# A change to a kernel

A Trainium2 kernel in Tile for eight cores. Each change is traced through the code before it is run; then its result is given, and at the end why.

## The inputs

From the reference program:

~~~python
kernel_name = 'mk_seq_postln_d1_jaxref_r8_549e9b'
_drawn_inputs = setup_float32
def setup_float32(seed: int=0):
    np.random.seed(seed)
    _w = jnp.asarray
    def _L0_attn_setup():
        import jax, jax.numpy as jnp
        import numpy as np
        HEAD_NUM = 16
        NEG_BIG = 1000000.0
        key = jax.random.key(0)
        ks = jax.random.split(key, 5)
        E = 128
        B, S = (1, 512)
        x = jax.random.normal(ks[0], (B, S, E), dtype=jnp.float32)
        W1 = jax.random.normal(ks[1], (E, 3 * E), dtype=jnp.float32) * (1.0 / np.sqrt(E))
        b1 = jax.random.normal(ks[2], (3 * E,), dtype=jnp.float32) * 0.02
        Wp = jax.random.normal(ks[3], (E, E), dtype=jnp.float32) * (1.0 / np.sqrt(E))
        bp = jax.random.normal(ks[4], (E,), dtype=jnp.float32) * 0.02
        return {'x': x, 'W1': W1, 'b1': b1, 'Wp': Wp, 'bp': bp}
    _L0_attn_in = _L0_attn_setup()
    def _L0_ffn_setup():
        import jax, jax.numpy as jnp
        import numpy as np
        DIM = 128
        def _reference_tuple_inner(x, W_r, W_k, W_v, mu_r, mu_k):
            B, T, C = x.shape
            x_prev = jnp.concatenate([jnp.zeros((B, 1, C), x.dtype), x[:, :-1, :]], axis=1)
            xr = mu_r * x + (1.0 - mu_r) * x_prev
            xk = mu_k * x + (1.0 - mu_k) * x_prev
            r = jax.nn.sigmoid(jnp.einsum('btc,dc->btd', xr, W_r))
            k = jnp.einsum('btc,dc->btd', xk, W_k)
            k_act = jnp.square(jax.nn.relu(k))
            out = r * jnp.einsum('btc,dc->btd', k_act, W_v)
            new_state = x[:, -1, :]
            return (out, new_state)
        key = jax.random.key(0)
        ks = jax.random.split(key, 6)
        B, T, C = (8, 256, DIM)
        x = jax.random.normal(ks[0], (B, T, C), dtype=jnp.float32)
        s = 1.0 / np.sqrt(C)
        W_r = jax.random.uniform(ks[1], (C, C), jnp.float32, -s, s)
        W_k = jax.random.uniform(ks[2], (C, C), jnp.float32, -s, s)
        W_v = jax.random.uniform(ks[3], (C, C), jnp.float32, -s, s)
        mu_r = jax.random.uniform(ks[4], (C,), jnp.float32)
        mu_k = jax.random.uniform(ks[5], (C,), jnp.float32)
        return {'x': x, 'W_r': W_r, 'W_k': W_k, 'W_v': W_v, 'mu_r': mu_r, 'mu_k': mu_k}
    _L0_ffn_in = _L0_ffn_setup()
    _d = {'L0_attn_x': _L0_attn_in['x'], 'L0_attn_W1': _L0_attn_in['W1'], 'L0_attn_b1': _L0_attn_in['b1'], 'L0_attn_Wp': _L0_attn_in['Wp'], 'L0_attn_bp': _L0_attn_in['bp'], 'L0_ffn_W_r': _L0_ffn_in['W_r'], 'L0_ffn_W_k': _L0_ffn_in['W_k'], 'L0_ffn_W_v': _L0_ffn_in['W_v'], 'L0_ffn_mu_r': _L0_ffn_in['mu_r'], 'L0_ffn_mu_k': _L0_ffn_in['mu_k']}
    _x0 = _d['L0_attn_x']
    _d['L0_attn_x'] = jax.random.normal(jax.random.fold_in(jax.random.key(0), 1), (16, 512, 128), dtype=_x0.dtype)
    del _x0
    return _d
def setup_float32(seed=0):
    import zlib
    import numpy as np
    out = dict(_drawn_inputs(seed))
    spreads = {}
    factors = {'L0_attn_b1': 3.065, 'L0_attn_bp': 2.784, 'L0_ffn_W_r': 3.182, 'L0_ffn_mu_r': 6.298}
    for name, (base, spread) in spreads.items():
        noise = np.random.default_rng([zlib.crc32(name.encode()), seed]).standard_normal(out[name].shape)
        drawn = base * np.exp(spread * noise) if base else spread * noise
        out[name] = jnp.asarray(drawn.astype(out[name].dtype))
    for name, factor in factors.items():
        out[name] = (out[name] * factor).astype(out[name].dtype)
    return out
def setup_inputs():
    return {k: jnp.asarray(v).astype(jnp.bfloat16) for k, v in setup_float32(0).items()}
~~~

## The kernel

This version passes the check below.

~~~python
import concourse.bass as bass
from concourse import mybir
BF = mybir.dt.bfloat16
F32 = mybir.dt.float32
ALU = mybir.AluOpType
ACT = mybir.ActivationFunctionType
PSUM = bass.MemoryType.PSUM
def input_shard_spec():
    return {"L0_attn_x": (("core_a", "core_b", "hbm"), None, None)}
def kernel(tc, ins, outs):
    nc = tc.nc
    x, W1, b1 = ins["L0_attn_x"], ins["L0_attn_W1"], ins["L0_attn_b1"]
    Wp, bp = ins["L0_attn_Wp"], ins["L0_attn_bp"]
    W_r, W_k, W_v = ins["L0_ffn_W_r"], ins["L0_ffn_W_k"], ins["L0_ffn_W_v"]
    mu_r, mu_k = ins["L0_ffn_mu_r"], ins["L0_ffn_mu_k"]
    out = outs[0]
    out_v = out[:, :, :].rearrange("(r b) (t p) f -> b t p r f", b=2, p=128)
    B, T, NB, H = 2, 512, 4, 16
    E = mybir.EngineType
    ENG = {E.PE, E.Activation, E.DVE, E.Pool}
    SCALE = float(8.0 ** -0.5)
    EPS = 1e-5
    with (
        tc.tile_pool(name="const", bufs=1) as cp,
        tc.tile_pool(name="work", bufs=3) as wp,
        tc.tile_pool(name="probs", bufs=6) as prp,
        tc.tile_pool(name="ps_s", bufs=2, space=PSUM) as ps_s,
        tc.tile_pool(name="ps_pv", bufs=2, space=PSUM) as ps_pv,
        tc.tile_pool(name="ps_t", bufs=2, space=PSUM) as ps_t,
    ):
        x_tok = cp.tile([128, B, NB, 128], BF, name="x_tok")
        xv = x[:, :, :].rearrange("b (t p) e -> b p t e", p=128)
        w1 = cp.tile([128, H, 3, 8], BF, name="w1")
        nc.sync.dma_start(out=x_tok[:, 0, 0], in_=xv[0][:, 0])
        nc.scalar.dma_start(out=w1[:].rearrange("p h s d -> p (h s d)"), in_=W1[:, :])
        b1_row = cp.tile([1, 3, H, 8], BF, name="b1_row")
        for s in range(3):
            nc.scalar.dma_start(out=b1_row[:, s], in_=b1[None, :].rearrange("o (h s d) -> o s h d", s=3, d=8)[:, s])
        nc.sync.dma_start(out=x_tok[:, 0, 1:4], in_=xv[0][:, 1:4])
        nc.sync.dma_start(out=x_tok[:, 1], in_=xv[1])
        wp_sb = cp.tile([128, 128], BF, name="wp_sb")
        nc.sync.dma_start(out=wp_sb[:], in_=Wp[:, :])
        bp_row = cp.tile([1, 128], BF, name="bp_row")
        nc.sync.dma_start(out=bp_row[:], in_=bp[None, :])
        wf_raw = cp.tile([128, 3, 128], BF, name="wf_raw")
        for k, w in enumerate((W_r, W_k, W_v)):
            nc.sync.dma_start(out=wf_raw[:, k], in_=w[:, :])
        mu_col = cp.tile([128, 2], BF, name="mu_col")
        nc.sync.dma_start(out=mu_col[:, 0:1], in_=mu_r[:, None])
        nc.sync.dma_start(out=mu_col[:, 1:2], in_=mu_k[:, None])
        ones_row = cp.tile([1, 128], BF, name="ones_row")
        nc.vector.memset(ones_row[:], 1.0)
        warm = cp.tile([1, 1], F32, name="warm")
        nc.scalar.activation(warm[:], ones_row[:, 0:1], ACT.Exp)
        ident = cp.tile([128, 128], BF, name="ident")
        nc.gpsimd.memset(ident[:], 1.0)
        nc.gpsimd.affine_select(ident[:], ident[:], pattern=[[-1, 128]], compare_op=ALU.is_equal,
                                fill=0.0, base=0, channel_multiplier=1)
        hm = cp.tile([128, 4], F32, name="hm")
        hb = cp.tile([128, 16], BF, name="hb")
        nc.gpsimd.memset(hb[:], 1.0)
        nc.gpsimd.affine_select(hb[:], hb[:], pattern=[[-8, 16]], compare_op=ALU.is_ge,
                                fill=0.0, base=0, channel_multiplier=1)
        nc.gpsimd.affine_select(hb[:], hb[:], pattern=[[8, 16]], compare_op=ALU.is_ge,
                                fill=0.0, base=7, channel_multiplier=-1)
        nc.vector.tensor_reduce(out=hm[:], in_=hb[:].rearrange("p (g i) -> p i g", i=4),
                                axis=mybir.AxisListType.X, op=ALU.add)
        nhalf = cp.tile([128, 2], F32, name="nhalf")
        nc.vector.memset(nhalf[:], -0.5)
        mk = cp.tile([128, 192], BF, name="mk")
        nc.gpsimd.memset(mk[:], 1.0)
        nc.gpsimd.affine_select(mk[0:64, 0:64], mk[0:64, 0:64], pattern=[[1, 64]], compare_op=ALU.is_ge,
                                fill=0.0, base=0, channel_multiplier=-1)
        nc.gpsimd.affine_select(mk[64:128, 0:64], mk[64:128, 0:64], pattern=[[1, 64]], compare_op=ALU.is_ge,
                                fill=0.0, base=0, channel_multiplier=-1)
        nc.gpsimd.affine_select(mk[64:128, 64:128], mk[64:128, 64:128], pattern=[[1, 64]], compare_op=ALU.is_ge,
                                fill=0.0, base=0, channel_multiplier=-1)
        nc.gpsimd.affine_select(mk[0:64, 128:192], mk[0:64, 128:192], pattern=[[1, 64]], compare_op=ALU.is_ge,
                                fill=0.0, base=0, channel_multiplier=-1)
        xT = cp.tile([128, B, T], BF, name="xT")
        qd = cp.tile([128, B, T], BF, name="qd")
        kT = cp.tile([128, B, T], BF, name="kT")
        qz = cp.tile([128, B, NB, 4, 128], BF, name="qz")
        vt = cp.tile([128, B, NB, H, 9], BF, name="vt")
        vr = cp.tile([128, B, NB, 8, 9], BF, name="vr")
        vc = cp.tile([128, B, NB, 8, 18], BF, name="vc")
        bias_c = cp.tile([128, 3], F32, name="bias_c")
        x1T = cp.tile([128, B, T + 2], BF, name="x1T")
        nc.gpsimd.memset(vt[:, :, :, :, 8:9], 1.0)
        nc.gpsimd.memset(vr[:, :, :, :, 8:9], 1.0)
        nc.gpsimd.memset(vc[:], 0.0)
        nc.gpsimd.memset(vc[0:64, :, :, :, 8:9], 1.0)
        nc.gpsimd.memset(vc[64:128, :, :, :, 17:18], 1.0)
        nc.gpsimd.memset(x1T[:, :, 0:2], 0.0)
        wq = cp.tile([128, 128], BF, name="wq")
        wk = cp.tile([128, 128], BF, name="wk")
        def prep(b, t0, t1, q_on_act):
            n, lo = t1 - t0, t0 * 128
            w = n * 128
            hi = lo + w
            ps_x = ps_t.tile([128, 1024], BF, name="ps_x", tag="t")
            for t in range(n):
                nc.tensor.transpose(ps_x[:, t * 128:(t + 1) * 128], x_tok[:, b, t0 + t], ident[:])
            nc.vector.tensor_copy(xT[:, b, lo:hi], ps_x[:, 0:w])
            yield
            ps_q = ps_t.tile([128, 512], F32, name="ps_q", tag="t")
            nc.tensor.matmul(ps_q[:, 0:w], wq[:], xT[:, b, lo:hi], start=True, stop=True)
            if q_on_act:
                nc.scalar.activation(qd[:, b, lo:hi], ps_q[:, 0:w], ACT.Identity, bias=bias_c[:, 0:1])
            else:
                nc.vector.tensor_scalar(qd[:, b, lo:hi], ps_q[:, 0:w], bias_c[:, 0:1], None, op0=ALU.add)
            ps_k = ps_t.tile([128, 512], F32, name="ps_k", tag="t")
            nc.tensor.matmul(ps_k[:, 0:w], wk[:], xT[:, b, lo:hi], start=True, stop=True)
            nc.vector.tensor_scalar(kT[:, b, lo:hi], ps_k[:, 0:w], bias_c[:, 1:2], None, op0=ALU.add)
            yield
            for i in range(4):
                nc.vector.tensor_scalar(qz[:, b, t0:t1, i, :], qd[:, b, lo:hi].rearrange("p (t q) -> p t q", q=128),
                                        hm[:, i:i + 1], None, op0=ALU.mult)
            yield
            ps_v = ps_t.tile([128, 4, H, 8], F32, name="ps_v", tag="t")
            ps_r = ps_t.tile([128, 4, 8, 8], F32, name="ps_r", tag="t")
            wv = w1[:, :, 2, :]
            wvo = w1[:].rearrange("p (j two) s d -> p j two s d", two=2)[:, :, 1, 2, :]
            for t in range(n):
                o = lo + t * 128
                nc.tensor.matmul(ps_v[:, t], xT[:, b, o:o + 128], wv, start=True, stop=True)
                nc.tensor.matmul(ps_r[0:64, t], xT[:, b, o + 64:o + 128], wvo, start=True, stop=True)
                nc.tensor.matmul(ps_r[64:128, t], xT[:, b, o:o + 64], wvo, start=True, stop=True)
            nc.vector.tensor_copy(vt[:, b, t0:t1, :, 0:8], ps_v[:, 0:n])
            nc.vector.tensor_copy(vr[:, b, t0:t1, :, 0:8], ps_r[:, 0:n])
            ev = vt[:, b, t0:t1].rearrange("p t (j two) d -> p t j two d", two=2)[:, :, :, 0, 0:8]
            for t in range(n):
                nc.gpsimd.tensor_copy(vc[0:64, b, t0 + t, :, 0:8], ev[0:64, t])
                nc.gpsimd.tensor_copy(vc[64:128, b, t0 + t, :, 9:17], vr[64:128, b, t0 + t, :, 0:8])
            yield
        bp2 = cp.tile([1, 128], BF, name="bp2")
        mu_f = cp.tile([128, 2, 2], F32, name="mu_f")
        wmix = cp.tile([128, 2, 2, 128], BF, name="wmix")
        wv_t = cp.tile([128, 128], BF, name="wv_t")
        def weights():
            bv_c = cp.tile([128, 1], BF, name="bv_c")
            nc.vector.tensor_copy(bv_c[:], bias_c[:, 2:3])
            ps_bp = ps_t.tile([128, 512], F32, name="ps_bp", tag="t")
            nc.tensor.matmul(ps_bp[0:1, 0:128], bv_c[:], wp_sb[:], start=True, stop=False)
            nc.tensor.matmul(ps_bp[0:1, 0:128], ones_row[:, 0:1], bp_row[:], start=False, stop=True)
            nc.vector.tensor_copy(bp2[:], ps_bp[0:1, 0:128])
            nc.vector.tensor_copy(mu_f[:, :, 0], mu_col[:])
            nc.vector.tensor_scalar(mu_f[:, :, 1], mu_col[:], -1.0, 1.0, op0=ALU.mult, op1=ALU.add)
            yield
            ps_w = ps_t.tile([128, 1024], BF, name="ps_w", tag="t")
            for k in range(3):
                nc.tensor.transpose(ps_w[:, k * 128:(k + 1) * 128], wf_raw[:, k], ident[:])
            for k in range(2):
                for c in range(2):
                    nc.vector.tensor_scalar(wmix[:, k, c], ps_w[:, k * 128:(k + 1) * 128], mu_f[:, k, c:c + 1], None,
                                            op0=ALU.mult)
            nc.vector.tensor_scalar(wv_t[:], ps_w[:, 256:384], 0.5, None, op0=ALU.mult)
            yield
        every = [[cp.tile([128, 8, 128], BF, name=f"ev{b}{t}") for t in range(NB)] for b in range(B)]
        def scores(slot):
            b, qb, kb, gp = slot
            s = ps_s.tile([128, 2, 512], F32, name="s", tag="s")
            k0 = kb * 128
            if kb < qb:
                for gg in range(2):
                    r = slice(32 * (2 * gp + gg), 32 * (2 * gp + gg) + 32)
                    nc.tensor.matmul(s[:, gg], kT[r, b, k0:k0 + 128], qz[r, b, qb], start=True, stop=True)
                return s
            for gg in range(2):
                r = slice(32 * (2 * gp + gg), 32 * (2 * gp + gg) + 32)
                qi = qz[r, b, qb].rearrange("p (pr two) q -> p two pr q", two=2)
                sv = s[:, gg, 0:384].rearrange("p (pr c) -> p pr c", c=192)
                kf, kl = kT[r, b, k0:k0 + 64], kT[r, b, k0 + 64:k0 + 128]
                nc.tensor.matmul(sv[0:64, :, 0:128], kf, qi[:, 0], start=True, stop=True)
                nc.tensor.matmul(sv[64:128, :, 64:128], kl, qi[:, 0, :, 64:128], start=True, stop=True)
                nc.tensor.matmul(sv[0:64, :, 128:192], kl, qi[:, 1, :, 64:128], start=True, stop=True)
                nc.tensor.matmul(sv[64:128, :, 0:64], kf, qi[:, 1, :, 0:64], start=True, stop=True)
                nc.tensor.matmul(sv[64:128, :, 128:192], kf, qi[:, 1, :, 64:128], start=True, stop=True)
            return s
        def expo(slot, s):
            b, qb, kb, gp = slot
            p = prp.tile([128, 2, 512], BF, name="p", tag="p")
            if kb < qb:
                nc.scalar.activation(p[:], s[:], ACT.Exp, scale=SCALE)
            else:
                nc.scalar.activation(p[:, :, 0:384], s[:, :, 0:384], ACT.Exp, scale=SCALE)
                pv4 = p[:, :, 0:384].rearrange("p g (pr c) -> p g pr c", c=192)
                nc.vector.tensor_tensor(pv4, pv4, mk[:].unsqueeze(1).unsqueeze(1).broadcast_to([128, 2, 2, 192]),
                                        ALU.mult)
            return p
        pvs = {}
        def pvmm(slot, p):
            b, qb, kb, gp = slot
            first = kb == qb and gp == 0
            last = gp == 1 and kb == (qb - 1 if qb else 0)
            if first:
                pvs[b, qb] = ps_pv.tile([128, 512], F32, name="pv", tag="pv")
            pv = pvs[b, qb]
            if kb < qb:
                for gg in range(2):
                    for i in range(4):
                        h = 4 * (2 * gp + gg) + i
                        nc.tensor.matmul(pv[:, h * 9:(h + 1) * 9], p[:, gg, i * 128:(i + 1) * 128], vt[:, b, kb, h],
                                         start=False, stop=last, skip_group_check=True)
            else:
                for gg in range(2):
                    for pr in range(2):
                        j = 2 * (2 * gp + gg) + pr
                        c = gg, pr * 192
                        st = first and gg == 0 and pr == 0
                        o = j * 18
                        nc.tensor.matmul(pv[0:64, o:o + 18], p[:, gg, c[1]:c[1] + 64], vc[:, b, kb, j],
                                         start=st, stop=last, skip_group_check=True)
                        nc.tensor.matmul(pv[64:128, o:o + 9], p[:, gg, c[1] + 64:c[1] + 128], vt[:, b, kb, 2 * j],
                                         start=st, stop=last, skip_group_check=True)
                        nc.tensor.matmul(pv[64:128, o + 9:o + 18], p[:, gg, c[1] + 128:c[1] + 192], vr[:, b, kb, j],
                                         start=False, stop=last, skip_group_check=True)
            return last
        def ln_stats(src, tag):
            st = wp.tile([128, 6], F32, name="st", tag="st" + tag)
            nc.vector.bn_stats(st[:], src)
            mv = wp.tile([128, 2], F32, name="mv", tag="mv" + tag)
            nc.vector.bn_aggr(mv[:], st[:])
            ve = wp.tile([128, 1], F32, name="ve", tag="ve" + tag)
            nc.vector.tensor_scalar(ve[:], mv[:, 1:2], EPS, None, op0=ALU.add)
            rs = wp.tile([128, 1], F32, name="rs", tag="rs" + tag)
            nc.gpsimd.tensor_tensor(rs[:], ve[:], nhalf[:, 0:1], ALU.pow)
            return mv, rs
        def tail(cc, b, qb):
            pv3 = pvs[b, qb][:, 0:144].rearrange("p (h d) -> p h d", d=9)
            rec = wp.tile([128, H], F32, name="rec", tag="rec")
            nc.vector.reciprocal(rec[:], pv3[:, :, 8])
            a = wp.tile([128, H, 8], BF, name="a", tag="a")
            nc.vector.tensor_tensor(a[:], pv3[:, :, 0:8], rec[:].unsqueeze(2).broadcast_to([128, H, 8]), ALU.mult)
            yield
            ps_a = ps_t.tile([128, 1024], BF, name="ps_a", tag="t")
            nc.tensor.transpose(ps_a[:, 0:128], a[:].rearrange("p h d -> p (h d)"), ident[:])
            aT = wp.tile([128, 128], BF, name="aT", tag="aT")
            nc.vector.tensor_copy(aT[:], ps_a[:, 0:128])
            yield
            ps1 = ps_t.tile([128, 512], F32, name="ps1", tag="t")
            nc.tensor.matmul(ps1[:, 0:128], xT[:, b, qb * 128:(qb + 1) * 128], ident[:], start=True, stop=False)
            nc.tensor.matmul(ps1[:, 0:128], ones_row[:], bp2[:], start=False, stop=False)
            nc.tensor.matmul(ps1[:, 0:128], aT[:], wp_sb[:], start=False, stop=True)
            mv, rs = ln_stats(ps1[:, 0:128], "1")
            yield
            x1 = wp.tile([128, 128], BF, name="x1", tag="x1")
            nc.vector.tensor_scalar(x1[:], ps1[:, 0:128], mv[:, 0:1], rs[:], op0=ALU.subtract, op1=ALU.mult)
            yield
            ps_x1 = ps_t.tile([128, 1024], BF, name="ps_x1", tag="t")
            nc.tensor.transpose(ps_x1[:, 0:128], x1[:], ident[:])
            o = 2 + qb * 128
            nc.vector.tensor_copy(x1T[:, b, o:o + 128], ps_x1[:, 0:128])
            yield
            cur, prev = x1T[:, b, o:o + 128], x1T[:, b, o - 1:o + 127]
            ps2 = ps_t.tile([128, 512], F32, name="ps2", tag="t")
            nc.tensor.matmul(ps2[:, 0:128], wmix[:, 1, 0], cur, start=True, stop=False)
            nc.tensor.matmul(ps2[:, 0:128], wmix[:, 1, 1], prev, start=False, stop=True)
            nc.tensor.matmul(ps2[:, 128:256], cur, wmix[:, 0, 0], start=True, stop=False)
            nc.tensor.matmul(ps2[:, 128:256], prev, wmix[:, 0, 1], start=False, stop=True)
            kr = wp.tile([128, 128], BF, name="kr", tag="kr")
            nc.vector.tensor_scalar(kr[:], ps2[:, 0:128], 0.0, None, op0=ALU.max)
            th = wp.tile([128, 128], BF, name="th", tag="th")
            nc.scalar.activation(th[:], ps2[:, 128:256], ACT.Tanh, scale=0.5)
            ka = wp.tile([128, 128], BF, name="ka", tag="ka")
            nc.vector.tensor_tensor(ka[:], kr[:], kr[:], ALU.mult)
            yield
            ps3 = ps_t.tile([128, 512], F32, name="ps3", tag="t")
            nc.tensor.matmul(ps3[:, 0:128], ka[:], wv_t[:], start=True, stop=True)
            u = wp.tile([128, 128], F32, name="u", tag="u")
            nc.vector.scalar_tensor_tensor(u[:], th[:], 1.0, ps3[:, 0:128], op0=ALU.add, op1=ALU.mult)
            s2 = wp.tile([128, 128], F32, name="s2", tag="s2")
            nc.vector.tensor_tensor(s2[:], u[:], x1[:], ALU.add)
            mv, rs = ln_stats(s2[:], "2")
            yield
            y = wp.tile([128, 128], BF, name="y", tag="y", bufs=8)
            nc.vector.tensor_scalar(y[:], s2[:], mv[:, 0:1], rs[:], op0=ALU.subtract, op1=ALU.mult)
            ev = every[b][qb]
            k = qb * 2 + b
            cc.remote_dma_broadcast_einops(ev[:], y[:], remote_sem=cc.sems[k], repeat="R p f -> S p R f")
            cc.wait_inc(cc.sems[k], 16, acquire=[ev[:]])
            nc.sync.dma_start(out=out_v[b][qb], in_=ev[:])
            yield
        def drain(gen):
            for _ in gen:
                pass
        ps_b = ps_t.tile([128, 512], F32, name="ps_b", tag="t")
        for s in range(3):
            nc.tensor.matmul(ps_b[:, s:s + 1], b1_row[:, s].rearrange("p h d -> p (h d)"), ones_row[:, 0:1], start=True, stop=True)
        nc.vector.tensor_copy(bias_c[:], ps_b[:, 0:3])
        nc.vector.tensor_copy(wq[:].rearrange("p (h d) -> p h d", d=8), w1[:, :, 0, :])
        nc.scalar.copy(wk[:].rearrange("p (h d) -> p h d", d=8), w1[:, :, 1, :])
        drain(prep(0, 0, 1, True))
        order = [(0, 0), (0, 1), (1, 0), (1, 1), (0, 2), (1, 2), (0, 3), (1, 3)]
        slots = [(b, qb, kb, gp) for b, qb in order for kb in [qb] + list(range(qb)) for gp in range(2)]
        before = {1: [(prep(0, 1, 4, False), 99)], 3: [(prep(1, 0, 4, False), 99)], 4: [(weights(), 1)]}
        with tc.collective(replica_groups=[list(range(8))], sems=8,
                           shared_outs=[e[:] for row in every for e in row]) as cc:
            with tc.manual_schedule(engines=ENG):
                S, P = {0: scores(slots[0])}, {}
                running = []
                lag = 2
                n = len(slots)
                for i in range(n + lag):
                    for gen, steps in before.get(i, []):
                        drain(gen)
                    if i + 1 < n:
                        S[i + 1] = scores(slots[i + 1])
                    if i < n:
                        P[i] = expo(slots[i], S.pop(i))
                    if i >= lag:
                        j = i - lag
                        if pvmm(slots[j], P.pop(j)):
                            running.append(tail(cc, *slots[j][0:2]))
                    for gen in list(running):
                        if next(gen, 0) == 0:
                            running.remove(gen)
                while running:
                    for gen in list(running):
                        if next(gen, 0) == 0:
                            running.remove(gen)
~~~

## The check

Each version is built for the chip and then run in the instruction-level simulator with its race detector on. The run must end, and the outputs must be finite and agree with the reference within bounds. A version can fail by a data race, a semaphore race, a deadlock, NaN or inf, wrong values, a read of memory that it has not written, or a refusal by the build. The simulator fills memory that was never written with NaN and refuses most reads of bytes that still belong to an earlier tile. Tile gives a tile its slot at its first write; tiles of one tag take their slots in the order in which the code first writes them, while other ready work may be reordered; a deadlock over slots is found when the kernel is built.

## Change 1, to the kernel above

~~~diff
--- before.py
+++ after.py
@@ -28,16 +28,16 @@
         tc.tile_pool(name="ps_pv", bufs=2, space=PSUM) as ps_pv,
         tc.tile_pool(name="ps_t", bufs=2, space=PSUM) as ps_t,
     ):
-        x_tok = cp.tile([128, B, NB, 128], BF, name="x_tok")
-        xv = x[:, :, :].rearrange("b (t p) e -> b p t e", p=128)
+        x_tok = cp.tile([128, NB, B, 128], BF, name="x_tok")
+        xv = x[:, :, :].rearrange("b (t p) e -> t p b e", p=128)
         w1 = cp.tile([128, H, 3, 8], BF, name="w1")
-        nc.sync.dma_start(out=x_tok[:, 0, 0], in_=xv[0][:, 0])
+        nc.sync.dma_start(out=x_tok[:, 0], in_=xv[0])
         nc.scalar.dma_start(out=w1[:].rearrange("p h s d -> p (h s d)"), in_=W1[:, :])
         b1_row = cp.tile([1, 3, H, 8], BF, name="b1_row")
         for s in range(3):
             nc.scalar.dma_start(out=b1_row[:, s], in_=b1[None, :].rearrange("o (h s d) -> o s h d", s=3, d=8)[:, s])
-        nc.sync.dma_start(out=x_tok[:, 0, 1:4], in_=xv[0][:, 1:4])
-        nc.sync.dma_start(out=x_tok[:, 1], in_=xv[1])
+        for t in range(1, NB):
+            nc.sync.dma_start(out=x_tok[:, t], in_=xv[t])
         wp_sb = cp.tile([128, 128], BF, name="wp_sb")
         nc.sync.dma_start(out=wp_sb[:], in_=Wp[:, :])
         bp_row = cp.tile([1, 128], BF, name="bp_row")
@@ -67,71 +67,42 @@
                                 axis=mybir.AxisListType.X, op=ALU.add)
         nhalf = cp.tile([128, 2], F32, name="nhalf")
         nc.vector.memset(nhalf[:], -0.5)
-        mk = cp.tile([128, 192], BF, name="mk")
-        nc.gpsimd.memset(mk[:], 1.0)
-        nc.gpsimd.affine_select(mk[0:64, 0:64], mk[0:64, 0:64], pattern=[[1, 64]], compare_op=ALU.is_ge,
-                                fill=0.0, base=0, channel_multiplier=-1)
-        nc.gpsimd.affine_select(mk[64:128, 0:64], mk[64:128, 0:64], pattern=[[1, 64]], compare_op=ALU.is_ge,
-                                fill=0.0, base=0, channel_multiplier=-1)
-        nc.gpsimd.affine_select(mk[64:128, 64:128], mk[64:128, 64:128], pattern=[[1, 64]], compare_op=ALU.is_ge,
-                                fill=0.0, base=0, channel_multiplier=-1)
-        nc.gpsimd.affine_select(mk[0:64, 128:192], mk[0:64, 128:192], pattern=[[1, 64]], compare_op=ALU.is_ge,
-                                fill=0.0, base=0, channel_multiplier=-1)
         xT = cp.tile([128, B, T], BF, name="xT")
         qd = cp.tile([128, B, T], BF, name="qd")
         kT = cp.tile([128, B, T], BF, name="kT")
         qz = cp.tile([128, B, NB, 4, 128], BF, name="qz")
         vt = cp.tile([128, B, NB, H, 9], BF, name="vt")
-        vr = cp.tile([128, B, NB, 8, 9], BF, name="vr")
-        vc = cp.tile([128, B, NB, 8, 18], BF, name="vc")
         bias_c = cp.tile([128, 3], F32, name="bias_c")
         x1T = cp.tile([128, B, T + 2], BF, name="x1T")
         nc.gpsimd.memset(vt[:, :, :, :, 8:9], 1.0)
-        nc.gpsimd.memset(vr[:, :, :, :, 8:9], 1.0)
-        nc.gpsimd.memset(vc[:], 0.0)
-        nc.gpsimd.memset(vc[0:64, :, :, :, 8:9], 1.0)
-        nc.gpsimd.memset(vc[64:128, :, :, :, 17:18], 1.0)
         nc.gpsimd.memset(x1T[:, :, 0:2], 0.0)
         wq = cp.tile([128, 128], BF, name="wq")
         wk = cp.tile([128, 128], BF, name="wk")
-        def prep(b, t0, t1, q_on_act):
-            n, lo = t1 - t0, t0 * 128
-            w = n * 128
-            hi = lo + w
+        def prep(t, on_act):
+            lo, hi = t * 128, t * 128 + 128
             ps_x = ps_t.tile([128, 1024], BF, name="ps_x", tag="t")
-            for t in range(n):
-                nc.tensor.transpose(ps_x[:, t * 128:(t + 1) * 128], x_tok[:, b, t0 + t], ident[:])
-            nc.vector.tensor_copy(xT[:, b, lo:hi], ps_x[:, 0:w])
-            yield
-            ps_q = ps_t.tile([128, 512], F32, name="ps_q", tag="t")
-            nc.tensor.matmul(ps_q[:, 0:w], wq[:], xT[:, b, lo:hi], start=True, stop=True)
-            if q_on_act:
-                nc.scalar.activation(qd[:, b, lo:hi], ps_q[:, 0:w], ACT.Identity, bias=bias_c[:, 0:1])
+            for b in range(B):
+                nc.tensor.transpose(ps_x[:, b * 128:(b + 1) * 128], x_tok[:, t, b], ident[:])
+            px = ps_x[:, 0:256].rearrange("p (b q) -> p b q", b=B)
+            xs, qs, ks = xT[:, :, lo:hi], qd[:, :, lo:hi], kT[:, :, lo:hi]
+            nc.vector.tensor_copy(xs, px)
+            yield
+            ps_qk = ps_t.tile([128, 2, B, 128], F32, name="ps_qk", tag="t")
+            nc.tensor.matmul(ps_qk[:, 0], wq[:], xs, start=True, stop=True)
+            nc.tensor.matmul(ps_qk[:, 1], wk[:], xs, start=True, stop=True)
+            nc.vector.tensor_scalar(qs, ps_qk[:, 0], bias_c[:, 0:1], None, op0=ALU.add)
+            if on_act:
+                nc.scalar.activation(ks, ps_qk[:, 1], ACT.Identity, bias=bias_c[:, 1:2])
             else:
-                nc.vector.tensor_scalar(qd[:, b, lo:hi], ps_q[:, 0:w], bias_c[:, 0:1], None, op0=ALU.add)
-            ps_k = ps_t.tile([128, 512], F32, name="ps_k", tag="t")
-            nc.tensor.matmul(ps_k[:, 0:w], wk[:], xT[:, b, lo:hi], start=True, stop=True)
-            nc.vector.tensor_scalar(kT[:, b, lo:hi], ps_k[:, 0:w], bias_c[:, 1:2], None, op0=ALU.add)
+                nc.vector.tensor_scalar(ks, ps_qk[:, 1], bias_c[:, 1:2], None, op0=ALU.add)
             yield
             for i in range(4):
-                nc.vector.tensor_scalar(qz[:, b, t0:t1, i, :], qd[:, b, lo:hi].rearrange("p (t q) -> p t q", q=128),
-                                        hm[:, i:i + 1], None, op0=ALU.mult)
-            yield
-            ps_v = ps_t.tile([128, 4, H, 8], F32, name="ps_v", tag="t")
-            ps_r = ps_t.tile([128, 4, 8, 8], F32, name="ps_r", tag="t")
-            wv = w1[:, :, 2, :]
-            wvo = w1[:].rearrange("p (j two) s d -> p j two s d", two=2)[:, :, 1, 2, :]
-            for t in range(n):
-                o = lo + t * 128
-                nc.tensor.matmul(ps_v[:, t], xT[:, b, o:o + 128], wv, start=True, stop=True)
-                nc.tensor.matmul(ps_r[0:64, t], xT[:, b, o + 64:o + 128], wvo, start=True, stop=True)
-                nc.tensor.matmul(ps_r[64:128, t], xT[:, b, o:o + 64], wvo, start=True, stop=True)
-            nc.vector.tensor_copy(vt[:, b, t0:t1, :, 0:8], ps_v[:, 0:n])
-            nc.vector.tensor_copy(vr[:, b, t0:t1, :, 0:8], ps_r[:, 0:n])
-            ev = vt[:, b, t0:t1].rearrange("p t (j two) d -> p t j two d", two=2)[:, :, :, 0, 0:8]
-            for t in range(n):
-                nc.gpsimd.tensor_copy(vc[0:64, b, t0 + t, :, 0:8], ev[0:64, t])
-                nc.gpsimd.tensor_copy(vc[64:128, b, t0 + t, :, 9:17], vr[64:128, b, t0 + t, :, 0:8])
+                nc.vector.tensor_scalar(qz[:, :, t, i, :], qs, hm[:, i:i + 1], None, op0=ALU.mult)
+            yield
+            ps_v = ps_t.tile([128, B, H, 8], F32, name="ps_v", tag="t")
+            for b in range(B):
+                nc.tensor.matmul(ps_v[:, b], xT[:, b, lo:hi], w1[:, :, 2, :], start=True, stop=True)
+            nc.vector.tensor_copy(vt[:, :, t, :, 0:8], ps_v[:])
             yield
         bp2 = cp.tile([1, 128], BF, name="bp2")
         mu_f = cp.tile([128, 2, 2], F32, name="mu_f")
@@ -156,130 +127,117 @@
                                             op0=ALU.mult)
             nc.vector.tensor_scalar(wv_t[:], ps_w[:, 256:384], 0.5, None, op0=ALU.mult)
             yield
-        every = [[cp.tile([128, 8, 128], BF, name=f"ev{b}{t}") for t in range(NB)] for b in range(B)]
+        every = [cp.tile([128, 8, 256 if k < 3 else 128], BF, name=f"ev{k}") for k in range(5)]
         def scores(slot):
             b, qb, kb, gp = slot
             s = ps_s.tile([128, 2, 512], F32, name="s", tag="s")
-            k0 = kb * 128
-            if kb < qb:
-                for gg in range(2):
-                    r = slice(32 * (2 * gp + gg), 32 * (2 * gp + gg) + 32)
-                    nc.tensor.matmul(s[:, gg], kT[r, b, k0:k0 + 128], qz[r, b, qb], start=True, stop=True)
-                return s
             for gg in range(2):
                 r = slice(32 * (2 * gp + gg), 32 * (2 * gp + gg) + 32)
-                qi = qz[r, b, qb].rearrange("p (pr two) q -> p two pr q", two=2)
-                sv = s[:, gg, 0:384].rearrange("p (pr c) -> p pr c", c=192)
-                kf, kl = kT[r, b, k0:k0 + 64], kT[r, b, k0 + 64:k0 + 128]
-                nc.tensor.matmul(sv[0:64, :, 0:128], kf, qi[:, 0], start=True, stop=True)
-                nc.tensor.matmul(sv[64:128, :, 64:128], kl, qi[:, 0, :, 64:128], start=True, stop=True)
-                nc.tensor.matmul(sv[0:64, :, 128:192], kl, qi[:, 1, :, 64:128], start=True, stop=True)
-                nc.tensor.matmul(sv[64:128, :, 0:64], kf, qi[:, 1, :, 0:64], start=True, stop=True)
-                nc.tensor.matmul(sv[64:128, :, 128:192], kf, qi[:, 1, :, 64:128], start=True, stop=True)
+                nc.tensor.matmul(s[:, gg], kT[r, b, kb * 128:kb * 128 + 128], qz[r, b, qb], start=True, stop=True)
             return s
         def expo(slot, s):
             b, qb, kb, gp = slot
-            p = prp.tile([128, 2, 512], BF, name="p", tag="p")
-            if kb < qb:
-                nc.scalar.activation(p[:], s[:], ACT.Exp, scale=SCALE)
-            else:
-                nc.scalar.activation(p[:, :, 0:384], s[:, :, 0:384], ACT.Exp, scale=SCALE)
-                pv4 = p[:, :, 0:384].rearrange("p g (pr c) -> p g pr c", c=192)
-                nc.vector.tensor_tensor(pv4, pv4, mk[:].unsqueeze(1).unsqueeze(1).broadcast_to([128, 2, 2, 192]),
-                                        ALU.mult)
+            p = prp.tile([128, 8, 128], BF, name="p", tag="p")
+            nc.scalar.activation(p[:], s[:], ACT.Exp, scale=SCALE)
+            if kb == qb:
+                nc.gpsimd.affine_select(p[:], p[:], pattern=[[0, 8], [1, 128]], compare_op=ALU.is_ge,
+                                        fill=0.0, base=0, channel_multiplier=-1)
             return p
         pvs = {}
         def pvmm(slot, p):
             b, qb, kb, gp = slot
             first = kb == qb and gp == 0
             last = gp == 1 and kb == (qb - 1 if qb else 0)
-            if first:
-                pvs[b, qb] = ps_pv.tile([128, 512], F32, name="pv", tag="pv")
-            pv = pvs[b, qb]
-            if kb < qb:
-                for gg in range(2):
-                    for i in range(4):
-                        h = 4 * (2 * gp + gg) + i
-                        nc.tensor.matmul(pv[:, h * 9:(h + 1) * 9], p[:, gg, i * 128:(i + 1) * 128], vt[:, b, kb, h],
-                                         start=False, stop=last, skip_group_check=True)
-            else:
-                for gg in range(2):
-                    for pr in range(2):
-                        j = 2 * (2 * gp + gg) + pr
-                        c = gg, pr * 192
-                        st = first and gg == 0 and pr == 0
-                        o = j * 18
-                        nc.tensor.matmul(pv[0:64, o:o + 18], p[:, gg, c[1]:c[1] + 64], vc[:, b, kb, j],
-                                         start=st, stop=last, skip_group_check=True)
-                        nc.tensor.matmul(pv[64:128, o:o + 9], p[:, gg, c[1] + 64:c[1] + 128], vt[:, b, kb, 2 * j],
-                                         start=st, stop=last, skip_group_check=True)
-                        nc.tensor.matmul(pv[64:128, o + 9:o + 18], p[:, gg, c[1] + 128:c[1] + 192], vr[:, b, kb, j],
-                                         start=False, stop=last, skip_group_check=True)
-            return last
-        def ln_stats(src, tag):
-            st = wp.tile([128, 6], F32, name="st", tag="st" + tag)
-            nc.vector.bn_stats(st[:], src)
-            mv = wp.tile([128, 2], F32, name="mv", tag="mv" + tag)
-            nc.vector.bn_aggr(mv[:], st[:])
-            ve = wp.tile([128, 1], F32, name="ve", tag="ve" + tag)
-            nc.vector.tensor_scalar(ve[:], mv[:, 1:2], EPS, None, op0=ALU.add)
-            rs = wp.tile([128, 1], F32, name="rs", tag="rs" + tag)
-            nc.gpsimd.tensor_tensor(rs[:], ve[:], nhalf[:, 0:1], ALU.pow)
+            single = qb == NB - 1
+            if first and (b == 0 or single):
+                pvs[b, qb] = ps_pv.tile([128, 512], F32, name="pv", tag="pv")[:, 0:288].rearrange(
+                    "p (b h d) -> p b h d", b=B, d=9)
+            pv = pvs[b if single else 0, qb]
+            start = first and (b == 0 or single)
+            for i in range(8):
+                h = 8 * gp + i
+                nc.tensor.matmul(pv[:, b, h], p[:, i], vt[:, b, kb, h], start=start and i == 0,
+                                 stop=last, skip_group_check=True)
+            return last and (single or b == 1)
+        def ln_stats(srcs, tag):
+            n = len(srcs)
+            mv = wp.tile([128, n, 2], F32, name="mv", tag="mv" + tag)
+            for b in range(n):
+                st = wp.tile([128, 6], F32, name="st", tag=f"st{b}" + tag)
+                nc.vector.bn_stats(st[:], srcs[b])
+                nc.vector.bn_aggr(mv[:, b], st[:])
+            rs = wp.tile([128, n], F32, name="rs", tag="rs" + tag)
+            nc.gpsimd.tensor_scalar(rs[:], mv[:, :, 1], EPS, None, op0=ALU.add)
+            nc.gpsimd.tensor_tensor(rs[:], rs[:], nhalf[:, 0:n], ALU.pow)
             return mv, rs
-        def tail(cc, b, qb):
-            pv3 = pvs[b, qb][:, 0:144].rearrange("p (h d) -> p h d", d=9)
-            rec = wp.tile([128, H], F32, name="rec", tag="rec")
-            nc.vector.reciprocal(rec[:], pv3[:, :, 8])
-            a = wp.tile([128, H, 8], BF, name="a", tag="a")
-            nc.vector.tensor_tensor(a[:], pv3[:, :, 0:8], rec[:].unsqueeze(2).broadcast_to([128, H, 8]), ALU.mult)
-            yield
-            ps_a = ps_t.tile([128, 1024], BF, name="ps_a", tag="t")
-            nc.tensor.transpose(ps_a[:, 0:128], a[:].rearrange("p h d -> p (h d)"), ident[:])
-            aT = wp.tile([128, 128], BF, name="aT", tag="aT")
-            nc.vector.tensor_copy(aT[:], ps_a[:, 0:128])
-            yield
-            ps1 = ps_t.tile([128, 512], F32, name="ps1", tag="t")
-            nc.tensor.matmul(ps1[:, 0:128], xT[:, b, qb * 128:(qb + 1) * 128], ident[:], start=True, stop=False)
-            nc.tensor.matmul(ps1[:, 0:128], ones_row[:], bp2[:], start=False, stop=False)
-            nc.tensor.matmul(ps1[:, 0:128], aT[:], wp_sb[:], start=False, stop=True)
-            mv, rs = ln_stats(ps1[:, 0:128], "1")
-            yield
-            x1 = wp.tile([128, 128], BF, name="x1", tag="x1")
-            nc.vector.tensor_scalar(x1[:], ps1[:, 0:128], mv[:, 0:1], rs[:], op0=ALU.subtract, op1=ALU.mult)
-            yield
-            ps_x1 = ps_t.tile([128, 1024], BF, name="ps_x1", tag="t")
-            nc.tensor.transpose(ps_x1[:, 0:128], x1[:], ident[:])
+        def tail(cc, b0, n, qb):
+            bs = slice(b0, b0 + n)
+            pv = pvs[b0, qb][:, bs]
+            rec = wp.tile([128, n, H], F32, name="rec", tag="rec")
+            nc.vector.reciprocal(rec[:], pv[:, :, :, 8])
+            a = wp.tile([128, n, H, 8], BF, name="a", tag="a")
+            nc.vector.tensor_tensor(a[:], pv[:, :, :, 0:8], rec[:].unsqueeze(3).broadcast_to([128, n, H, 8]), ALU.mult)
+            yield
+            yield
+            ps_a = ps_t.tile([128, 8, 128], BF, name="ps_a", tag="t")
+            for b in range(n):
+                nc.tensor.transpose(ps_a[:, b], a[:, b].rearrange("p h d -> p (h d)"), ident[:])
+            aT = wp.tile([128, n, 128], BF, name="aT", tag="aT")
+            nc.vector.tensor_copy(aT[:], ps_a[:, 0:n])
+            yield
+            ps1 = ps_t.tile([128, 4, 128], F32, name="ps1", tag="t")
+            for b in range(n):
+                nc.tensor.matmul(ps1[:, b], xT[:, b0 + b, qb * 128:(qb + 1) * 128], ident[:], start=True, stop=False)
+                nc.tensor.matmul(ps1[:, b], ones_row[:], bp2[:], start=False, stop=False)
+                nc.tensor.matmul(ps1[:, b], aT[:, b], wp_sb[:], start=False, stop=True)
+            mv, rs = ln_stats([ps1[:, b] for b in range(n)], "1")
+            yield
+            yield
+            x1 = wp.tile([128, n, 128], BF, name="x1", tag="x1")
+            for b in range(n):
+                nc.vector.tensor_scalar(x1[:, b], ps1[:, b], mv[:, b, 0:1], rs[:, b:b + 1], op0=ALU.subtract, op1=ALU.mult)
+            yield
+            ps_x1 = ps_t.tile([128, 8, 128], BF, name="ps_x1", tag="t")
+            for b in range(n):
+                nc.tensor.transpose(ps_x1[:, b], x1[:, b], ident[:])
             o = 2 + qb * 128
-            nc.vector.tensor_copy(x1T[:, b, o:o + 128], ps_x1[:, 0:128])
-            yield
-            cur, prev = x1T[:, b, o:o + 128], x1T[:, b, o - 1:o + 127]
-            ps2 = ps_t.tile([128, 512], F32, name="ps2", tag="t")
-            nc.tensor.matmul(ps2[:, 0:128], wmix[:, 1, 0], cur, start=True, stop=False)
-            nc.tensor.matmul(ps2[:, 0:128], wmix[:, 1, 1], prev, start=False, stop=True)
-            nc.tensor.matmul(ps2[:, 128:256], cur, wmix[:, 0, 0], start=True, stop=False)
-            nc.tensor.matmul(ps2[:, 128:256], prev, wmix[:, 0, 1], start=False, stop=True)
-            kr = wp.tile([128, 128], BF, name="kr", tag="kr")
-            nc.vector.tensor_scalar(kr[:], ps2[:, 0:128], 0.0, None, op0=ALU.max)
-            th = wp.tile([128, 128], BF, name="th", tag="th")
-            nc.scalar.activation(th[:], ps2[:, 128:256], ACT.Tanh, scale=0.5)
-            ka = wp.tile([128, 128], BF, name="ka", tag="ka")
+            nc.vector.tensor_copy(x1T[:, bs, o:o + 128], ps_x1[:, 0:n])
+            yield
+            cur, prev = x1T[:, bs, o:o + 128], x1T[:, bs, o - 1:o + 127]
+            ps2 = ps_t.tile([128, 2, B, 128], F32, name="ps2", tag="t")
+            nc.tensor.matmul(ps2[:, 0, 0:n], wmix[:, 1, 0], cur, start=True, stop=False)
+            nc.tensor.matmul(ps2[:, 0, 0:n], wmix[:, 1, 1], prev, start=False, stop=True)
+            for b in range(n):
+                nc.tensor.matmul(ps2[:, 1, b], cur[:, b], wmix[:, 0, 0], start=True, stop=False)
+                nc.tensor.matmul(ps2[:, 1, b], prev[:, b], wmix[:, 0, 1], start=False, stop=True)
+            kr = wp.tile([128, n, 128], BF, name="kr", tag="kr")
+            nc.vector.tensor_scalar(kr[:], ps2[:, 0, 0:n], 0.0, None, op0=ALU.max)
+            yield
+            th = wp.tile([128, n, 128], BF, name="th", tag="th")
+            nc.scalar.activation(th[:], ps2[:, 1, 0:n], ACT.Tanh, scale=0.5)
+            ka = wp.tile([128, n, 128], BF, name="ka", tag="ka")
             nc.vector.tensor_tensor(ka[:], kr[:], kr[:], ALU.mult)
             yield
-            ps3 = ps_t.tile([128, 512], F32, name="ps3", tag="t")
-            nc.tensor.matmul(ps3[:, 0:128], ka[:], wv_t[:], start=True, stop=True)
-            u = wp.tile([128, 128], F32, name="u", tag="u")
-            nc.vector.scalar_tensor_tensor(u[:], th[:], 1.0, ps3[:, 0:128], op0=ALU.add, op1=ALU.mult)
-            s2 = wp.tile([128, 128], F32, name="s2", tag="s2")
+            ps3 = ps_t.tile([128, 4, 128], F32, name="ps3", tag="t")
+            for b in range(n):
+                nc.tensor.matmul(ps3[:, b], ka[:, b], wv_t[:], start=True, stop=True)
+            u = wp.tile([128, n, 128], F32, name="u", tag="u")
+            nc.vector.scalar_tensor_tensor(u[:], th[:], 1.0, ps3[:, 0:n], op0=ALU.add, op1=ALU.mult)
+            s2 = wp.tile([128, n, 128], F32, name="s2", tag="s2")
             nc.vector.tensor_tensor(s2[:], u[:], x1[:], ALU.add)
-            mv, rs = ln_stats(s2[:], "2")
-            yield
-            y = wp.tile([128, 128], BF, name="y", tag="y", bufs=8)
-            nc.vector.tensor_scalar(y[:], s2[:], mv[:, 0:1], rs[:], op0=ALU.subtract, op1=ALU.mult)
-            ev = every[b][qb]
-            k = qb * 2 + b
-            cc.remote_dma_broadcast_einops(ev[:], y[:], remote_sem=cc.sems[k], repeat="R p f -> S p R f")
+            mv, rs = ln_stats([s2[:, b] for b in range(n)], "2")
+            yield
+            yield
+            y = wp.tile([128, n, 128], BF, name="y", tag=f"y{n}", bufs=4)
+            for b in range(n):
+                nc.vector.tensor_scalar(y[:, b], s2[:, b], mv[:, b, 0:1], rs[:, b:b + 1], op0=ALU.subtract, op1=ALU.mult)
+            k = qb + (b0 if n == 1 else 0)
+            ev = every[k]
+            cc.remote_dma_broadcast_einops(ev[:], y[:].rearrange("p b f -> p (b f)"), remote_sem=cc.sems[k],
+                                           repeat="R p f -> S p R f")
             cc.wait_inc(cc.sems[k], 16, acquire=[ev[:]])
-            nc.sync.dma_start(out=out_v[b][qb], in_=ev[:])
+            for b in range(n):
+                nc.sync.dma_start(out=out_v[b0 + b][qb], in_=ev[:, :, b * 128:(b + 1) * 128])
             yield
         def drain(gen):
             for _ in gen:
@@ -290,20 +248,23 @@
         nc.vector.tensor_copy(bias_c[:], ps_b[:, 0:3])
         nc.vector.tensor_copy(wq[:].rearrange("p (h d) -> p h d", d=8), w1[:, :, 0, :])
         nc.scalar.copy(wk[:].rearrange("p (h d) -> p h d", d=8), w1[:, :, 1, :])
-        drain(prep(0, 0, 1, True))
-        order = [(0, 0), (0, 1), (1, 0), (1, 1), (0, 2), (1, 2), (0, 3), (1, 3)]
-        slots = [(b, qb, kb, gp) for b, qb in order for kb in [qb] + list(range(qb)) for gp in range(2)]
-        before = {1: [(prep(0, 1, 4, False), 99)], 3: [(prep(1, 0, 4, False), 99)], 4: [(weights(), 1)]}
-        with tc.collective(replica_groups=[list(range(8))], sems=8,
-                           shared_outs=[e[:] for row in every for e in row]) as cc:
+        drain(prep(0, True))
+        slots = [(b, qb, kb, gp) for qb in range(NB) for b in range(B)
+                 for kb in [qb] + list(range(qb)) for gp in range(2)]
+        def side():
+            yield from prep(1, False)
+            yield from weights()
+            yield from prep(2, False)
+            for _ in range(4):
+                yield
+            yield from prep(3, False)
+        with tc.collective(replica_groups=[list(range(8))], sems=5, shared_outs=[e[:] for e in every]) as cc:
             with tc.manual_schedule(engines=ENG):
                 S, P = {0: scores(slots[0])}, {}
-                running = []
+                running = [side()]
                 lag = 2
                 n = len(slots)
                 for i in range(n + lag):
-                    for gen, steps in before.get(i, []):
-                        drain(gen)
                     if i + 1 < n:
                         S[i + 1] = scores(slots[i + 1])
                     if i < n:
@@ -311,7 +272,8 @@
                     if i >= lag:
                         j = i - lag
                         if pvmm(slots[j], P.pop(j)):
-                            running.append(tail(cc, *slots[j][0:2]))
+                            b, qb = slots[j][0:2]
+                            running.append(tail(cc, b, 1, qb) if qb == NB - 1 else tail(cc, 0, 2, qb))
                     for gen in list(running):
                         if next(gen, 0) == 0:
                             running.remove(gen)
~~~

### Trace

1. Hunks, in order.
 - `x_tok` becomes `[128, NB, B, 128]`; `xv` becomes `t p b e`; there are four loads, one per block.
 - `mk`, `vr` and `vc` go, with their memsets and selects.
 - `prep(t, on_act)` handles one block of both batches. Its tag "t" tiles are `ps_x`, `ps_qk` and `ps_v`.
 - `every` becomes five tiles, three of width 256 and two of width 128.
 - `scores` uses one full matmul per `gg`. `expo` writes `p` as `[128, 8, 128]` and masks on Pool.
 - `pvmm` puts two batches in one `pv` bank for qb 0..2, and one batch per tile for qb 3.
 - `ln_stats` and `tail` take n batches, with extra empty yields. `ps1` is now held over two yields and `ps2` over one.
 - Semaphores go from 8 to 5, with `k = qb + (b0 if n == 1 else 0)`.
 - `side()` replaces `before`, and the loop picks the tail's n.

2. Loads. `xv[t]` has shape [128, 2, 128] and `x_tok[:, t]` has [128, 2, 128]. `prep` reads `x_tok[:, t, b]`, token p of block t of batch b. The four loads cover t = 0..3, so every byte is written under that name.

3. Removed names. Do any reads of `mk`, `vr`, `vc`, `qi` or `sv` remain? Their users in `scores`, `expo`, `pvmm` and `prep` are all replaced. The ones column of `vt` keeps its memset `vt[:, :, :, :, 8:9]`, and `prep` writes only 0:8.

4. Is each operand in `prep` ready before its reader? The loop's last act in trip i is `next(gen, 0)`, which gives None at a yield; `None == 0` is false, so the generator stays. `side` goes: trip 0 `ps_x(1)`, 1 `ps_qk(1)`, 2 `qz(1)`, 3 `vt(1)`, 4 and 5 `weights`, 6 to 9 `prep(2)`, 10 to 13 empty, 14 to 17 `prep(3)`.
 Slots: qb 0 has 4 (0..3), qb 1 has 8 (4..11), qb 2 has 12 (12..23), qb 3 has 16 (24..39).
 `scores(slots[4])` comes in trip 3, after `qz(1)` in trip 2. `scores(slots[12])` comes in trip 11, after trip 8. `scores(slots[24])` comes in trip 23, after trip 16. `pvmm` of slot 4 comes in trip 6, after `vt(1)` in trip 3. All writes precede their reads in program order, so the dependency tracking sees them.

5. Shapes in `prep`. `ps_qk` is 2*2*128*4 = 2048 bytes, exactly one bank. The second `start=True`, on `ps_qk[:, 1]`, clears written bits of the bank, but the first product is one finished matmul, and only bits are cleared, not data. DVE reads half 0 while ACT may read half 1 in `prep(0, True)`: is that a bank collision? The two accesses are in one tile, and Tile serializes any same-bank pair of two engines, so no.

6. Mask. `affine_select` keeps where `0*i + q - partition >= 0`. Partition is the key and q the query, so keys up to the query stay, for all 8 heads. The columns of `s` are gg*512 + i*128 + q, flattened the same as `p`'s (8, 128). Pool touches only `p`, which is in SBUF. Unmasked future scores do pass through Exp, but they have the same kind of magnitude as earlier off-diagonal scores, and the select replaces them before use.
 One question stays: `nc.scalar.activation(p[:], s[:], ...)` now has out [128, 8, 128] against in [128, 2, 512]. Both have 1024 elements per partition in the same order. Whether the builder insists on equal shapes is not shown; the printed lines give no refusal.

7. Accumulation in `pv`. 2*16*9 = 288 columns, 1152 bytes, one bank. For qb 0: slot 0 (b 0, gp 0) sends `start=True` at i = 0 only, with 128 output partitions, so bits of the bank clear in all four quadrants. The Trainium skill's PSUM page says later matmuls without the flag overwrite where the bit is clear and add where set; groups on disjoint columns may share a bank this way. Batch 1's columns are therefore overwritten on first use and added to later, with no second start to clear batch 0's bits. For qb 3, `single` gives each batch its own tile and its own start; batch 1 uses columns 144 to 287 of its tile, and `tail(cc, 1, 1, 3)` reads `pvs[1, 3][:, 1:2]`, those same columns. `last` comes at kb = qb-1, the final kb in `[qb] + list(range(qb))`, so the tail sees complete sums.

8. Slots of "pv" (2). Tiles: qb 0 (trip 2), qb 1 (trip 6), qb 2 (trip 14), (0,3) (trip 26), (1,3) (trip 34). The third needs qb 0's reads, in trip 5; the fourth qb 1's, in trip 13; the fifth qb 2's, in trip 25. Each release is earlier in code than the need.

9. Slots of "t" (2), the danger under `manual_schedule`: can `ps1` be held while two other tiles must be live at once? If so, PE would wait on `x1`, which stands later in DVE's order. Tail offsets: 0 `rec`, 2 `ps_a`, 3 `ps1`, 5 `x1`, 6 `ps_x1`, 7 `ps2`, 8 `th`, 9 `ps3`, 11 `y`.
 Tail qb 0 starts in trip 5: `ps_a` 7, `ps1` 8, `x1` 10. Within that stretch `side` gives only `ps_v(2)` in trip 9. One tile, one other slot.
 `ps2` in trip 12, `th` in trip 13: `side` is in its four empty yields. `ps3` in trip 14 follows `ps_x(3)`, both released in the same trip.
 Tail qb 1 starts in trip 13: `ps1` 16, `ps_v(3)` 17, `x1` 18. Again one.
 Tail qb 2 starts in trip 25, tail (0,3) in 33, tail (1,3) in 41; `side` is over. Tail 2 holds `ps2` over 32 to 33, and tail (0,3) has its `ps_a` only in 35. Tail (0,3) holds `ps1` 36 to 38 alone, and `ps2` 40 to 41 while tail (1,3) only does `rec`. Its `ps3` in 42 precedes tail (1,3)'s `ps_a` in 43. No cycle.

10. `weights` against the tails. `bp2` is issued in trip 4 and read in trip 8; `wmix` and `wv_t` are issued in trip 5 and read from trip 12.

11. Groups in `ps1` and `ps2`. In `ps1`, each b runs its three matmuls to the end before the next `start`. In `ps2`, half 0's pair ends before half 1's first start. No open group loses its bits.

12. `ln_stats`. Pool reads `mv[:, :, 1]` and writes `rs`, both SBUF; `nhalf[:, 0:n]` has two columns. Only DVE reads PSUM. The in-place `pow` follows the add under Tile's dependencies.

13. `x1T` across blocks: `prev` starts at o-1. For qb 1, column 129 is written by tail qb 0 in trip 11 and read in trip 20. For qb 0, column 1 is the memset zero.

14. Exchange. k runs 0, 1, 2, 3, 4: one semaphore and one `ev` each, so no increments mix. `y` has [128, n*128], matching `ev`'s f of 256 or 128. The wait for 16 per broadcast keeps its form, with one broadcast per semaphore. The stores slice `ev[:, :, b*128:(b+1)*128]` into `out_v[b0 + b][qb]`, both [128, 8, 128]. `y2` is used three times and `y1` twice, within `bufs=4`.

15. Weighing: no certain fault was found. The riskiest new access is `ps1`, held over two yields in a two-slot pool; at most one other tile comes in while it is held. The sharing of one `pv` bank is closed by `start=start and i == 0`. What remains is the unequal view shapes in `expo`'s activation, a possible build refusal. The forecast is a pass.

Verdict before the run: it passes the check (chance of passing: 84 in 100).

### Result

The version passed the check.

## Why change 1 passed

A near version read memory that it had not written, or went out of bounds:

~~~text
concourse.bass_interp.WorkerFailure: Worker process crashed during simulation: 1 (exit code 1), 2 (exit code 1), 3 (exit code 1), 4 (exit code 1), 5 (exit code 1), 6 (exit code 1), 7 (exit code 1), 8 (exit code 1)
Worker 1 raised RuntimeError: Attempt to read data for sbuf tensor kT_151 (id: 21) accessed memory that's uninitialized
(The other workers' errors are in this exception's `raised`, and on stderr.)
~~~

From that version to this one:

~~~diff
--- before.py
+++ after.py
@@ -255,8 +255,6 @@
             yield from prep(1, False)
             yield from weights()
+            yield from prep(2, False)
             for _ in range(4):
-                yield
-            yield from prep(2, False)
-            for _ in range(6):
                 yield
             yield from prep(3, False)
~~~

The deciding place is block 2; block 1 has less margin (`qz` in trip 2, scores in trip 3), but both versions treat it alike. The loop issues `S[i + 1] = scores(slots[i + 1])` before it advances `running`, so a step of `side()` must have run in an earlier trip than the scores that read it.

`slots[12]`, (0, 2, 2, 0), is the first to read block 2 of `kT` and `qz`, in trip 11. In the passing version `prep(1, False)` takes trips 0 to 3, `weights()` 4 and 5, and `yield from prep(2, False)` trips 6 to 9: `kT` in 7, `qz` in 8. After `for _ in range(4):` (10 to 13) `prep(3, False)` takes 14 to 17, with `qz` in 16, before the scores of `slots[24]` in trip 23.

The near version put four empty yields before `prep(2, False)`, moving it to trips 10 to 13. `kT` of block 2 is then written in trip 11, after that trip's scores, and `qz` in trip 12. That matches the message, `kT_151` "accessed memory that's uninitialized"; the message does not name the reader, but only `scores` reads `kT`, and only the scores of `slots[12]` come before block 2's `kT` is written, so it is that matmul.

The deciding rule comes from the code's issue order: a read issued before its writer gets no dependency on that write. The message shows the simulator refusing such a read.

On a chip. No chip run of this version is shown, and a pass in the simulator leaves that open.

The trace in hindsight. Step 4 decided it: `slots[12]` is scored "in trip 11, after trip 8", and that margin is what the near version lost. Step 15 names `ps1` as the riskiest access instead; the near run broke at the `kT` order.

Step 7, "`last` comes at kb = qb-1", is false for qb 0, where `(qb - 1 if qb else 0)` gives 0. Step 12, "`nhalf[:, 0:n]` has two columns", is false for n = 1, where it has one. Neither affects the result.

The other trips, slots and semaphore counts recount correctly. The pass settles step 6's doubt: the builder accepted `activation` from [128, 2, 512] to [128, 8, 128].

To carry over. When preparation moves into a generator advanced once per loop trip, number the trips and check that each block's writes fall in an earlier trip than the first score that reads them, counting the one-slot look-ahead and the order within a trip.
